# A change to a kernel

A Trainium2 kernel in raw Bass. Each change is traced through the code before it is run; then its result is given, and at the end why.

## The inputs

From the reference program:

~~~python
kernel_name = 'mk_adaln_d1_jaxref_r4_bd0e4c'
~~~

The reference program's inputs, by name, type and shape:

~~~text
L0_attn_hidden_states: float32 [4, 1024, 256]
L0_attn_Wq: float32 [256, 256]
L0_attn_Wk: float32 [256, 256]
L0_attn_Wv: float32 [256, 256]
L0_attn_Wg: float32 [256, 256]
L0_attn_Wo: float32 [256, 256]
L0_attn_lepe_w: float32 [256, 1, 5]
L0_attn_lepe_b: float32 [256]
L0_ffn_router_weight: float32 [32, 256]
L0_ffn_e_score_bias: float32 [32]
L0_ffn_gate_up_proj: float32 [32, 256, 256]
L0_ffn_down_proj: float32 [32, 256, 128]
L0_ffn_shared_gate_w: float32 [256, 256]
L0_ffn_shared_up_w: float32 [256, 256]
L0_ffn_shared_down_w: float32 [256, 256]
L0_c: float32 [4, 256]
L0_wmod: float32 [256, 1536]
~~~

## The kernel

This version passes the check below. Parts that the changes do not touch are left out, as marked.

~~~python
from contextlib import ExitStack
import numpy as np
import concourse.bass as bass
from concourse import mybir
F32 = mybir.dt.float32
I32 = mybir.dt.int32
U32 = mybir.dt.uint32
ALU = mybir.AluOpType
ACT = mybir.ActivationFunctionType
AX_X = mybir.AxisListType.X
PE, DVE, ACTE = mybir.EngineType.PE, mybir.EngineType.DVE, mybir.EngineType.Activation
P = 128
B, S, D = 4, 1024, 256
H, DK = 8, 32
HW = DK // 2
C = D // P
HC = H // C
VW = P + 2
TILES = S // P
HALF = 512
HALVES = S // HALF
# ... lines 22 to 24 left out
NT = T // P
TAPS = 5
PAD = TAPS // 2
E, I, TOPK = 32, 128, 6
# ... lines 29 to 31 left out
EPS = 1e-5
# ... lines 33 to 35 left out
RSQRT_SEED = float(0x5F3759DF)
ROW = D + 2 * E
REGION = T + P
# ... lines 39 to 49 left out
PART = TPH
PARTS = NT // PART
ORDER = [0, 1, PARTS - 2, PARTS - 1] + list(range(2, PARTS - 2))
BEFORE = 4
FULL = (T - S) * TOPK // P - E
assert FULL == BLOCKS // 2 and FULL % UNROLL == 0
def adaln_block_kernel(nc, x, w_q, w_k, w_v, w_g, w_o, lepe_w, lepe_b, w_router, e_bias, w_experts,
                       w_sg, w_su, w_sd, c_t, w_mod, rope_dim, consts, rank_consts, out):
    ctx = ExitStack()
    with ctx:
# ... lines 60 to 63 left out
        def sem(name):
            return ctx.enter_context(nc.semaphore(name))
# ... lines 66 to 68 left out
        ps_narrow = psum("ps_narrow", [P, 2, 512])
        ps_wide = psum("ps_wide", [P, 2, 2, 512])
        ps_kv = psum("ps_kv", [P, C, 512])
        x2 = sb("x2", [P, NT, D])
# ... lines 73 to 80 left out
        before = rcst[:, 0:P]
# ... lines 82 to 96 left out
        at = [0]
        def take(*shape, overlay=None, rows_=P):
            n = int(np.prod(shape))
            o = at[0] if overlay is None else overlay
            if overlay is None:
                at[0] += n
            assert o + n <= ARENA, (o, n)
            v = arena[0:rows_, o:o + n]
            if len(shape) == 2:
                v = v.rearrange("p (a b) -> p a b", a=shape[0])
            if len(shape) == 3:
                v = v.rearrange("p (a b c) -> p a b c", a=shape[0], b=shape[1])
            return v
        wall = take(E, WCOLS)
        wall_end = at[0]
        at[0] = 0
        fin = [[take(PART, D) for _ in range(TOPK)] for _ in range(FIN)]
        assert at[0] <= wall_end
        at[0] = 0
# ... lines 116 to 129 left out
        mod_col = take(2 * C, B)
        mod_bcol = take(2 * C)
# ... lines 132 to 134 left out
        xhat = take(TILES, D, overlay=turn_at)
        kt_at = at[0]
        kt = take(C, S)
        num = take(HALVES, C, HALF, overlay=kt_at)
        qt = take(C, S)
        gt = take(C, S)
        lepe_at = at[0]
        lepe = take(C, S)
        lepe_rows = take(TILES, D, overlay=lepe_at)
        vsum_h = take(C, HALVES)
# ... lines 145 to 149 left out
        h1_at = at[0]
        h1t = take(C, S)
        rden_x = take(TILES, P, overlay=h1_at, rows_=TILES * H)
        at[0] = max(at[0], wall_end)
        wr = take(C, E)
        h2t_at = at[0]
        h2t = take(C, S)
        yb = take(BUF, D, overlay=h2t_at)
        h2_at = at[0]
        h2 = take(TILES, D)
        wgu = take(4, DOWN, overlay=h2_at)
        hrow_at = at[0]
        hrow_odd = take(TILES, ROW)
        wmod = take(C, MOD, overlay=h2t_at)
        sc_b = take(C * B, P, overlay=h2t_at + C * MOD)
        assert C * MOD + C * B * P <= C * S + TILES * D
# ... lines 166 to 176 stand in the diff
        prob = take(TILES, E)
        psm = take(TILES)
        score = take(TILES, E + 2)
        left_at = at[0]
# ... lines 181 to 183 left out
        counted_at = at[0]
        counted = [take(TILES, LEAD + E) for _ in range(3)]
# ... lines 186 to 188 left out
        tab_of = [take(3, FULL, overlay=left_at, rows_=1), take(3, FULL, overlay=counted_at, rows_=1)]
        started = take(FULL, overlay=counted_at + 3 * FULL, rows_=E)
        assert left_at + 3 * FULL <= left_at + TILES * (E + 2) + TILES * 8
        routing_end, at[0] = at[0], routing_at
# ... lines 193 to 195 left out
        at[0] = max(at[0], routing_end)
        wsg = take(C, D)
        wsu = take(C, D)
        wsd = take(C, D)
        ring_at = at[0]
# ... lines 201 to 207 stand in the diff
        late = [take(C, HALF, overlay=LATE_AT + i * C * HALF) for i in range(3)]
# ... lines 209 to 215 stand in the diff
        dest = sb("dest", [P, BUF], U32)
        s_w_mod, s_w_proj, s_w = sem("s_modulation_in"), sem("s_projections_in"), sem("s_weights_in")
        s_x_first, s_x_rest = sem("s_x_first_in"), sem("s_x_rest_in")
        s_stored = sem("s_padding_block_and_h2_stored")
        s_scat = [sem(f"s_rows_scattered{b}") for b in range(B)]
        s_pad = sem("s_padding_written")
        s_wall = sem("s_experts_in")
        s_shared_in = sem("s_shared_weights_in")
        s_h2p = [sem(f"s_h2_part_in{i}") for i in range(PARTS)]
# ... lines 225 to 230 stand in the diff
        s_squares = [sem("s_squares1"), sem("s_squares2")]
        s_xhat = sem("s_xhat")
        s_tr = sem("s_transposed")
# ... lines 234 to 236 left out
        s_qk, s_qkread, s_vt, s_g = sem("s_qk_rotated"), sem("s_qk_read"), sem("s_vt_copied"), sem("s_g_copied")
# ... lines 238 to 245 left out
        s_o = sem("s_o_gated")
# ... lines 247 to 268 left out
        s_fin = [sem(f"s_outputs_in{i}") for i in range(PARTS)]
        s_fin_pe = [sem(f"s_outputs_in_for_tensor{i}") for i in range(PARTS)]
# ... lines 271 to 291 left out
        def _(sp):
            sp.dma_start(x2[:, 0:TILES, :], x_v[0]).then_inc(s_x_first, 16)
# ... lines 294 to 299 left out
            for b in range(1, B):
                sp.dma_start(x2[:, b * TILES:(b + 1) * TILES, :], x_v[b]).then_inc(s_x_rest, 16)
            sp.wait_ge(s_pad_row, 1)
            sp.dma_start(rows[E * REGION:E * REGION + P, :], pad_row[:]).then_inc(s_stored, 16)
            def keep_h2(b):
                sp.wait_ge(s_h2t, (b + 1) * PAIRS)
                for hf in range(HALVES):
                    sp.dma_start(h2_cols[b * HALVES + hf], h2t[:, :, hf * HALF:(hf + 1) * HALF]).then_inc(s_stored, 16)
# ... lines 308 to 313 left out
            sp.wait_ge(s_stored, 16 + 16 * (B - 1) * HALVES)
            sp.wait_ge(s_gp, B * HALVES)
            load_h2(0)
            sp.wait_ge(s_kv, B)
            sp.wait_ge(s_conv, B)
            for e in range(EARLY):
                sp.dma_start(wall[:, e], w_experts[:, e]).then_inc(s_wall, 16)
            sp.wait_ge(s_rdb, B * HALVES)
            load_h2(1)
            sp.wait_ge(s_x2, B * HALVES)
# ... lines 324 to 328 left out
            def write_padding(e):
                first = sp.value_load(pad_at[0:1, e:e + 1], min_val=0, max_val=E * REGION - P)
                sp.dma_start(rows[bass.ds(first, P), :], pad_row[:]).then_inc(s_pad, 16)
            def load_blocks(g, first_round):
                for u in range(BUF):
# ... lines 334 to 337 left out
                    sp.dma_start(xb[:, u, :], rows[bass.ds(at_row, P), :]).then_inc(s_xb[u], 16)
# ... lines 339 to 342 left out
            for b in range(B - 1):
                sp.wait_ge(s_scat[b], 16 * TILES * TOPK)
# ... lines 345 to 355 left out
            sp.wait_ge(s_scat[B - 1], 16 * TILES * TOPK)
# ... lines 357 to 364 left out
            for n in range(PARTS):
                if n >= FIN:
                    sp.wait_ge(s_res, n - FIN + 1)
                first = ORDER[n] * PART * P
# ... lines 369 to 371 left out
                if n in (1, 2):
                    sp.wait_ge(s_su, BEFORE + n)
                    load_h2(BEFORE + 1 + n)
        @block.gpsimd
        def _(pool):
            last_row = nc.gpsimd.to_reg(E * REGION - 1)
            last_out = nc.gpsimd.to_reg(OUT_ROWS - 1)
            def scatter_row(b, n):
                t, k = n // TOPK, n % TOPK
                nc.gpsimd.indirect_dma_start(rows, bass.IndirectOffsetOnAxis(ap=slots_i[b % 2][:, t, k:k + 1], axis=0),
                                             hrows[b % 2][:, t, :], None, bounds_check=last_row,
                                             oob_is_err=True).then_inc(s_scat[b], 16)
# ... lines 384 to 388 left out
            for j in range(BLOCKS):
# ... lines 390 to 392 left out
                nc.gpsimd.indirect_dma_start(outs, bass.IndirectOffsetOnAxis(ap=dest[:, u:u + 1], axis=0),
# ... lines 394 to 396 left out
                if j % 2 and n < TILES * TOPK:
                    scatter_row(B - 1, n)
        @block.scalar
        def _(act):
# ... lines 401 to 405 left out
            def norm_sums(norm, b, dump):
                for t in range(TILES):
                    if norm == 1 and t % TPH == 0:
                        act.wait_ge(s_x2, b * HALVES + t // TPH + 1)
                        alone(t // TPH)
                    elif t == 0:
                        alone(0)
                    last = nc.scalar.activation(dump[:, t:t + 1, :], x2[:, bass.ds(b * TILES + t, 1), :], ACT.Identity,
                                                scale=-1.0 / D, accum_out=neg_mean[norm][:, t:t + 1])
                last.then_inc(s_means[norm], 1)
                act.wait_ge(s_means[norm], b + 1)
                alone(2)
                for t in range(TILES):
                    last = nc.scalar.activation(dump[:, t:t + 1, :], x2[:, bass.ds(b * TILES + t, 1), :], ACT.Square,
                                                bias=neg_mean[norm][:, t:t + 1], accum_out=squares[norm][:, t:t + 1])
                last.then_inc(s_squares[norm], 1)
            def shared_silu(i):
                act.wait_ge(s_sg, i + 1)
# ... lines 424 to 431 stand in the diff
                    for c in range(C):
                        last = nc.scalar.activation(h1t[:, c, p * 2 * P:(p + 1) * 2 * P],
                                                    ps_narrow[:, p % 2, c * 2 * P:(c + 1) * 2 * P], ACT.Identity,
                                                    bias=mod_bcol[:, c:c + 1], scale=mod_bcol[:, C + c:C + c + 1])
# ... lines 436 to 441 left out
                def copy_vt(hf, slot):
                    act.wait_ge(s_vp, b * HALVES + hf + 1)
                    for c in range(C):
                        last = nc.scalar.activation(vt[:, c, PAD + hf * HALF:PAD + (hf + 1) * HALF], ps_wide[:, slot, c],
                                                    ACT.Identity, accum_out=vsum_h[:, c, hf:hf + 1])
                    last.then_inc(s_vt, 1)
                def copy_g(hf, slot):
                    act.wait_ge(s_gp, b * HALVES + hf + 1)
                    nc.scalar.copy(gt[:, :, hf * HALF:(hf + 1) * HALF], ps_wide[:, slot]).then_inc(s_g, 1)
                if isinstance(b, int) and b == 0:
                    act.wait_ge(s_bcol, 1)
                    for p in range(PAIRS):
# ... lines 454 to 469 stand in the diff
                    act.wait_ge(s_vt, b * HALVES + HALVES)
                    for c in range(C):
                        last = nc.scalar.activation(lepe[:, c], vt[:, c, 0:S], ACT.Identity, bias=lb[:, c:c + 1],
                                                    scale=lw[:, c, 0:1])
                    last.then_inc(s_tap, 1)
                    copy_g(1, 1)
                if back:
                    act.wait_ge(s_stored, 16 + (b - 1) * (16 * HALVES))
# ... lines 478 to 481 left out
                def copy_rows():
                    a = b - 1
                    if a >= 2:
                        act.wait_ge(s_scat[a - 2], 16 * TILES * TOPK)
                    nc.scalar.copy(hrows[a % 2][:, :, 0:D], h2).then_inc(s_hrow, 1)
# ... lines 487 to 489 left out
                if front:
                    for p in range(PAIRS - 1):
                        copy_kv(p)
                if back:
                    exponentials()
                if front:
                    copy_kv(PAIRS - 1)
                if back:
                    if not front:
# ... lines 499 to 504 stand in the diff
                        act.wait_ge(s_num, b * HALVES + hf + 1)
                        for m in range(C):
                            src = ps_kv[:, m] if hf else ps_wide[:, 1, m]
                            last = nc.scalar.activation(num[:, hf, m], src, ACT.Identity, bias=vsum[:, m:m + 1])
                        last.then_inc(s_numc, 1)
                if back and follows:
                    copy_rows()
                if follows:
                    act.wait_ge(s_bcol, b + 2)
# ... lines 514 to 516 left out
            for i in range(2, BEFORE):
# ... lines 518 to 528 left out
            def copy_weights(j, u, early):
# ... lines 530 to 532 left out
                nc.scalar.copy(wgu[:, u % 4:u % 4 + 1, :], wall[:, bass.ds(e, 1), 0:DOWN]).then_inc(s_wgu, 1)
            def steps(g, first, last):
                for u in range(UNROLL):
                    j = g * UNROLL + u
                    if not (last and u == UNROLL - 1):
                        copy_block(j + 1, u + 1, first and u == 0)
                    if not (last and u >= UNROLL - 3):
                        copy_weights(j + 3, u + 3, first and u == 0)
                    silu(j, u, first and u < 2)
            G = BLOCKS // UNROLL
            act.wait_ge(s_wall, 16 * E)
            act.wait_ge(s_sd, BEFORE)
            act.wait_ge(s_slot, B + 1)
# ... lines 546 to 554 left out
            def put_out(n):
                act.wait_ge(s_res, n + 1)
                tiles = slice(ORDER[n] * PART, (ORDER[n] + 1) * PART)
                act.dma_start(out_v[:, tiles, :], x2[:, tiles, :]).then_inc(s_out, 16)
# ... lines 559 to 565 stand in the diff
                put_out(n)
            act.wait_ge(s_out, 16 * PARTS)
        @block.tensor
        def _(pe):
# ... lines 570 to 572 left out
            for m in range(2 * C):
                for c in range(C):
                    last = mm(ps_narrow[:, 0, m * B:(m + 1) * B], wmod[:, c, m * P:(m + 1) * P], sc[:, c, :],
# ... lines 576 to 578 left out
            def mod_rows(b):
                if b:
                    pe.wait_ge(s_mod_row, b)
                else:
                    pe.wait_ge(s_cond_spread, 1)
                for n in range(2):
                    for c in range(C):
                        last = mm(ps_kv[:, n], sc_b[:, c * B + b, :], wmod[:, c, GATES + n * HALF:GATES + (n + 1) * HALF],
# ... lines 587 to 594 left out
            def shared_gate(i):
# ... lines 596 to 599 left out
                else:
                    pe.wait_ge(s_shared_in, 16 * len(SHARED_LOADS))
                    pe.wait_ge(s_x2, B * HALVES - 1)
                shared(wsg, i, 0, s_sg)
            def shared_up(i):
                if i:
                    pe.wait_ge(s_sm, i)
                else:
                    pe.wait_ge(s_x2, B * HALVES)
# ... lines 609 to 618 left out
            def count(late_half, ps):
                pe.wait_ge(s_slot, B + late_half)
# ... lines 621 to 637 left out
            def body(b, front, back, follows):
                def turn(src, ready, done, first, p):
                    pe.wait_ge(ready, first + p + 1)
# ... lines 641 to 645 left out
                def turn_kv(p):
                    for i in range(2):
                        k_row = ps_wide[:, p % 2, 0, i * D:(i + 1) * D].rearrange("p (c h n) -> p c h n", c=C, h=2)
                        v_row = ps_wide[:, p % 2, 1, i * D:(i + 1) * D].rearrange("p (c n) -> p c n", c=C)
                        cols = slice((2 * p + i) * P, (2 * p + i + 1) * P)
                        for c in range(C):
                            nc.tensor.transpose(k_row[:, :, c, :], kt[:, c, cols], ident)
                            last = nc.tensor.transpose(v_row[:, c], vt[:, c, slice(PAD + cols.start, PAD + cols.stop)], ident)
                    last.then_inc(s_kvt, 1)
                def project(w, rhs, hf, slot, done):
                    for m in range(C):
                        for c in range(C):
                            last = mm(ps_wide[:, slot, m], w[:, c, m * P:(m + 1) * P], rhs[:, c, hf * HALF:(hf + 1) * HALF],
# ... lines 659 to 665 left out
                                      wo_g[:, c, :], start=(c == 0), stop=(c == C - 1))
                    last.then_inc(s_wo, 1)
                def rank():
                    pe.wait_ge(s_mask, b)
# ... lines 670 to 676 stand in the diff
                        for p in range(PAIRS):
                            if p >= 2:
                                pe.wait_ge(s_h1, p - 1)
                            turn(xhat, s_xhat, s_tr, 0, p)
                    pe.wait_ge(s_h1, b * PAIRS + 2)
                    if later:
                        pe.wait_ge(s_x2, b * HALVES - 1)
                    project(wq, h1t, 0, 0, s_qkp)
                    if later:
                        pe.wait_ge(s_x2, b * HALVES)
                    project(wk, h1t, 0, 1, s_qkp)
                    if first:
# ... lines 689 to 693 left out
                    if first:
                        mod_rows(1)
                    pe.wait_ge(s_h1, b * PAIRS + 4)
                    pe.wait_ge(s_vt, b * HALVES + 1)
                    project(wq, h1t, 1, 0, s_qkp)
                    pe.wait_ge(s_g, b * HALVES + 1)
                    project(wk, h1t, 1, 1, s_qkp)
                    if first:
# ... lines 702 to 706 left out
                    if first:
                        mod_rows(3)
                if not front:
# ... lines 710 to 732 left out
                if front:
                    pe.wait_ge(s_qk, b * 4 + 4)
                    for p in range(PAIRS):
                        if p == 0:
                            pe.wait_ge(s_vt, b * HALVES + 2)
                        elif p == 1:
                            pe.wait_ge(s_g, b * HALVES + 2)
# ... lines 740 to 742 left out
                if front:
                    if first:
                        pe.wait_ge(s_mod_row, B)
# ... lines 746 to 751 left out
                if hurry:
                    rank()
                if front:
                    pe.wait_ge(s_kvm, b + 1)
                    if back:
# ... lines 757 to 762 left out
                if front:
                    def numerators(hf):
                        for m in range(C):
                            last = mm(ps_kv[:, m] if hf else ps_wide[:, 1, m], kvm[:, m, :],
                                      qt[:, m, hf * HALF:(hf + 1) * HALF], start=True, stop=True)
# ... lines 768 to 771 left out
                                      rden_x[:, hf * TPH:(hf + 1) * TPH, :], start=True, stop=True)
                        last.then_inc(s_rdb, 1)
                    numerators(0)
# ... lines 775 to 781 stand in the diff
                if not front:
                    shared_gate(2)
                    shared_down(1)
                    shared_up(2)
                if front:
                    pe.wait_ge(s_rdx, b + 1)
# ... lines 788 to 794 stand in the diff
                        pe.wait_ge(s_taken, b + 1)
                    if p >= 2:
                        pe.wait_ge(s_h1, (b + 1) * PAIRS + p - 1)
                    turn(xhat, s_xhat, s_tr, (b + 1) * PAIRS, p)
                if follows:
                    turn_next(0)
                    turn_next(1)
                if front:
# ... lines 803 to 809 stand in the diff
                    turn_next(3)
                if front:
                    pe.wait_ge(s_o, b * HALVES + 2)
                    project_out(1)
            rounds(pe, body)
            for i in range(2, BEFORE):
                if i + 1 < BEFORE:
                    shared_gate(i + 1)
                shared_down(i)
                if i + 1 < BEFORE:
# ... lines 820 to 828 left out
            def gate_up(j, u, early):
# ... lines 830 to 833 left out
                for half in range(2):
                    for c in range(C):
                        first = c * 2 * I + half * I
                        last = mm(ps_wide[:, 0, u % 2, half * P:(half + 1) * P], wgu[:, u % 4, first:first + I],
# ... lines 838 to 856 left out
            pe.wait_ge(s_sx, BEFORE)
# ... lines 858 to 870 left out
            for n in range(PARTS):
                i = BEFORE + n
                if i < PARTS:
# ... lines 874 to 883 left out
                if i < PARTS:
                    shared_down(i)
        @block.vector
        def _(dve):
            v = nc.vector
            linked = [0]
            def link(ins):
                ins.then_inc(s_link, 1)
                linked[0] += 1
# ... lines 893 to 913 stand in the diff
            for m in counted:
                v.memset(m[:, :, 0:LEAD], 0.0)
            v.memset(score[:, :, E:E + 2], SENTINEL).then_inc(s_slot, 1)
            v.memset(rden, 0.0).then_inc(s_taken, 1)
# ... lines 918 to 931 stand in the diff
            v.tensor_scalar(tok, tok0, -float(T), None, ALU.add)
            dve.wait_ge(s_w_proj, WAIT_PROJ)
            def mod_rows(b):
                dve.wait_ge(s_mod_sums, b + 2)
                for i in (0, 3):
# ... lines 937 to 939 left out
                    link(v.scalar_tensor_tensor(size, sign, -1.0, sign, ALU.mult, ALU.max))
                    v.tensor_scalar(size, size, GATE_MIN, None, ALU.max)
                    link(v.tensor_scalar(sign, sign, 0.0, 2.0, ALU.is_ge, ALU.mult))
                    link(v.scalar_tensor_tensor(mod_row[:, b, i, :], sign, -1.0, size, ALU.add, ALU.mult))
                v.tensor_copy(mod_row[:, b, 1, :], ps_kv[:, 0, D:2 * D])
                v.tensor_scalar(mod_row[:, b, 2, :], ps_kv[:, 1, 0:D], 1.0, None, ALU.add).then_inc(s_mod_row, 1)
            def gate_of(n):
                return mod_row[:, n * PART // TILES, 3:4, :].to_broadcast([P, PART, D])
            def shared_mid(i):
                dve.wait_ge(s_sgs, i + 1)
                dve.wait_ge(s_su, i + 1)
                v.tensor_tensor(mid[i], mid[i], ps_wide[:, 1], ALU.mult).then_inc(s_sm, 1)
            def shared_add(i):
                dve.wait_ge(s_sd, i + 1)
                by_tile = ps_kv[:].rearrange("p a (t d) -> p (a t) d", d=D)
                part = x2[:, ORDER[i] * PART:(ORDER[i] + 1) * PART, :]
                link(v.tensor_tensor(by_tile, by_tile, gate_of(ORDER[i]), ALU.mult))
                v.tensor_tensor(part, part, by_tile, ALU.add).then_inc(s_sx, 1)
            def body(b, front, back, follows):
                a = b - 1
                def rotate(hf, slot, n):
# ... lines 961 to 963 left out
                    if n > 1:
                        dve.wait_ge(s_qk, b * 4 + n - 1)
# ... lines 966 to 968 left out
                    v.tensor_tensor(turned, ps_wide[:, slot], rdim[:, 1:2, cols].to_broadcast([P, C, HALF]),
                                    ALU.mult).then_inc(s_qkread, 1)
                    dve.wait_ge(s_qkread, b * 4 + n)
                    if not is_q:
                        v.tensor_tensor(kt[:, 0, cols], straight[:, 0], turned[:, 1], ALU.subtract)
                        v.tensor_tensor(kt[:, 1, cols], straight[:, 1], turned[:, 0], ALU.add).then_inc(s_qk, 1)
# ... lines 975 to 979 left out
                    last.then_inc(s_qk, 1)
                def add_o(hf):
                    dve.wait_ge(s_wo, b * HALVES + hf + 1)
                    part = x2[:, bass.ds(b * TILES + hf * TPH, TPH), :]
                    v.tensor_tensor(part, part, ps_wide[:, hf].rearrange("p a (t d) -> p (a t) d", d=D), ALU.add).then_inc(s_x2, 1)
# ... lines 985 to 989 left out
                def choose():
# ... lines 991 to 1005 left out
                    for t in range(TILES):
                        last = v.tensor_tensor(seen[:, t + 1, :], seen[:, t, :], mask[:, t, :], ALU.add)
# ... lines 1008 to 1010 left out
                def take_ranks():
                    dve.wait_ge(s_rank, b)
                    v.tensor_tensor(comb, ps_narrow[:, 1, 0:TILES * E].rearrange("p (t e) -> p t e", e=E),
                                    base1[:, None, :].to_broadcast(wide), ALU.add).then_inc(s_taken, 1)
                    dve.wait_ge(s_taken, b + 1)
                    link(v.tensor_tensor(comb, comb, mask, ALU.mult))
                def slots():
                    if a >= 2:
                        dve.wait_ge(s_scat[a - 2], 16 * TILES * TOPK)
                    hrow, slot_i = hrows[a % 2], slots_i[a % 2]
                    v.tensor_copy(seen[:, 0, :], seen[:, TILES, :])
                    for t in range(TILES):
                        last = v.max(slot8[:, t, :], comb[:, t, :])
                    link(last)
                    v.tensor_scalar(slot_i[:, :, 0:TOPK], slot8[:, :, 0:TOPK], -1.0, None, ALU.add)
                    link(v.tensor_tensor(comb, prob, mask, ALU.mult))
                    link(v.tensor_reduce(psm, comb, AX_X, ALU.add))
                    link(v.tensor_scalar(psm, psm, NORM_MIN, None, ALU.max))
                    link(v.reciprocal(psm, psm))
                    v.tensor_tensor(hrow[:, :, D:D + E], comb, psm[:, :, None].to_broadcast(wide), ALU.mult)
                    for n, shift in enumerate(SHIFTS):
                        src, dst = counted[(n + 1) % 2 + 1 if n else 0], counted[n % 2 + 1]
                        link(v.tensor_tensor(dst[:, :, LEAD:], src[:, :, LEAD:], src[:, :, LEAD - shift:LEAD - shift + E], ALU.add))
                    link(v.scalar_tensor_tensor(hrow[:, :, D + E:ROW], dst[:, :, LEAD:], float(T),
# ... lines 1035 to 1047 stand in the diff
                def convolve(taps):
                    for j in taps:
                        for c in range(C):
                            last = v.scalar_tensor_tensor(lepe[:, c], vt[:, c, j:j + S], lw[:, c, j:j + 1], lepe[:, c],
                                                          ALU.mult, ALU.add)
# ... lines 1053 to 1057 left out
                first = isinstance(b, int) and b == 0
                if front:
                    rotate(0, 0, 1)
                    rotate(0, 1, 2)
                    if first:
# ... lines 1063 to 1070 stand in the diff
                    if first:
                        mod_rows(2)
                        mod_rows(3)
                if back:
                    modulate()
                if not front:
                    shared_mid(0)
                if front:
                    v.tensor_tensor(wo_g, wo, mod_row[:, bass.ds(b, 1), 0, :].to_broadcast([P, C, D]), ALU.mult).then_inc(s_wg, 1)
# ... lines 1080 to 1094 stand in the diff
                    dve.wait_ge(s_kv, b + 1)
                    for c in range(C):
                        v.tensor_tensor(kvm[:, c], ps_kv[:, c, 0:P], kv_mask, ALU.mult)
                        last = v.tensor_scalar(ksm[:, c], den_mask, ps_kv[:, c, P:P + 1], None, ALU.mult)
                    last.then_inc(s_kvm, 1)
                    if first:
                        norm_next()
                if hurry:
                    take_ranks()
                    slots()
                elif back:
                    choose()
                if front:
                    dve.wait_ge(s_den, b + 1)
                    den = rden[:, 0:TILES * H]
                    link(v.tensor_scalar(den, ps_narrow[:, 0, 0:TILES * H], float(S), None, ALU.add))
                    v.reciprocal(den, den).then_inc(s_rden, 1)
                    if first:
                        convolve(range(2, 3))
                    dve.wait_ge(s_rdt, b + 1)
                    v.tensor_tensor(rden_x, ps_narrow[0:TILES * H, 0:1, 0:P].to_broadcast([TILES * H, TILES, P]),
# ... lines 1116 to 1122 stand in the diff
                if back and not hurry:
                    take_ranks()
                if not front:
                    shared_mid(1)
                    slots()
                if front:
                    for hf in range(HALVES):
                        cols = slice(hf * HALF, (hf + 1) * HALF)
                        dve.wait_ge(s_numc, b * HALVES + hf + 1)
                        dve.wait_ge(s_rdb, b * HALVES + hf + 1)
                        v.tensor_tensor(num[:, hf], num[:, hf], ps_wide[:, hf], ALU.mult).then_inc(s_rdread, 1)
                        dve.wait_ge(s_rdread, b * HALVES + hf + 1)
                        if hf == 0:
                            dve.wait_ge(s_conv, b + 1)
                        link(v.tensor_tensor(num[:, hf], num[:, hf], lepe[:, :, cols], ALU.add))
# ... lines 1138 to 1152 stand in the diff
                if late_half:
                    link(v.tensor_tensor(pad_f[:], ps[0:1, 1, E:2 * E], base1[0:1, :], ALU.add))
                    v.tensor_scalar(pad_at[:], pad_f[:], -1.0, None, ALU.add).then_inc(s_table, 1)
                link(v.tensor_scalar(ei[:, 0:1], ps[0:E, 1, 0:1], float(P - 1 if late_half else 0), None, ALU.add))
# ... lines 1157 to 1162 left out
            def compare_blocks(late_half, ps):
                dve.wait_ge(s_end, late_half + 1)
                if late_half:
                    link(v.tensor_copy(ecol[:, 7:8], ps[0:E, 1, 1:2]))
                    link(v.tensor_tensor(ecol[:, 5:6], ecol[:, 7:8], ecol[:, 4:5], ALU.add))
                    v.tensor_scalar(started, block_no, ecol[:, 7:8], None, ALU.is_ge)
                    v.tensor_scalar(ended, block_no, ecol[:, 5:6], None, ALU.is_ge).then_inc(s_cmp, 1)
                else:
                    link(v.tensor_tensor(ecol[:, 1:2], ps[0:E, 1, 1:2], ecol[:, 0:1], ALU.add))
                    link(v.tensor_scalar(ecol[:, 2:3], ps[0:E, 1, 1:2], -1.0, float(FULL), ALU.mult, ALU.add))
# ... lines 1173 to 1175 left out
                    v.tensor_scalar(ecol[:, 6:7], ecol[:, 2:3], -1.0, None, ALU.mult)
            def make_table(late_half, ps):
                dve.wait_ge(s_find, late_half + 1)
                tab_f, to = tab_of[late_half], slice(late_half * FULL, (late_half + 1) * FULL)
                f_e, f_before = ps[0:1, 1, P:P + FULL], ps[0:1, 1, 2 * P:2 * P + FULL]
                v.tensor_scalar(table[:, 0, to], f_e, float(E - 1), None, ALU.min)
                link(v.scalar_tensor_tensor(tab_f[:, 0, :], f_before, -1.0, block_no[0:1, :], ALU.mult, ALU.add))
# ... lines 1183 to 1186 left out
            def middle(j, u, early):
# ... lines 1188 to 1190 left out
                v.tensor_tensor(hmid[:, u % 2, :], hsil[:, u % 2, :], ps_wide[:, 0, u % 2, P:2 * P], ALU.mult).then_inc(s_hm, 1)
            def weigh(j, e, n, u):
                if not (isinstance(n, int) and n == 0):
                    dve.wait_ge(s_put[u % BUF], n * 16)
                v.tensor_copy(dest[:, u % BUF:u % BUF + 1], xb[:, u % BUF, bass.ds(e + D + E, 1)]).then_inc(s_dest, 1)
                dve.wait_ge(s_y, j + 1)
                v.tensor_scalar(yb[:, u % BUF, :], ps_wide[:, 1, u % 2, 0:D], xb[:, u % BUF, bass.ds(e + D, 1)], None,
                                ALU.mult).then_inc(s_yc, 1)
# ... lines 1199 to 1227 left out
            def finish(n):
# ... lines 1229 to 1237 left out
                v.tensor_tensor(part, part, f[0], ALU.add).then_inc(s_res, 1)
# ... lines 1239 to 1245 left out
def kernel(**inputs):
# ... lines 1247 to 1263 left out
    scale = np.float32(DK ** -0.5)
# ... lines 1265 to 1298 left out
~~~

## The check

Each version is built for the chip and then run in the instruction-level simulator with its race detector on. The run must end, and the outputs must be finite and agree with the reference within bounds. A version can fail by a data race, a semaphore race, a deadlock, NaN or inf, wrong values, a read of memory that it has not written, or a refusal by the build. The simulator fills memory that was never written with NaN and refuses most reads of bytes that still belong to an earlier tile. The race detector takes semaphore waits and drains, with what follows from them, as order. Queue order serves between TensorE's matmuls and transposes, except in the row-tile case below; on another engine it does not order a compute instruction's write after an earlier compute instruction's read, whatever the distance. It also counts as data races, when nothing orders them, two engines on one PSUM bank and 32-partition quadrant, reads included; two matmuls from different row tiles of one tiling mode into one bank and quadrant; and two Pool instructions in which different Q7 cores both read or both write the same 16 partitions, the cores being counted from each operand's start partition. A wait on an engine's compute instruction covers its earlier compute instructions. Most reads of SBUF or PSUM bytes last written under another tensor's name are refused, padding included.

## Change 1, to the kernel above

~~~diff
--- before.py
+++ after.py
@@ -166,11 +166,10 @@
         gate_tmp = take(2, D, overlay=hrow_at)
         routing_at = at[0]
         ebias = take(E)
-        neg_mean = [take(TILES) for _ in range(2)]
-        squares = [take(TILES) for _ in range(2)]
-        rs_v = take(TILES)
-        rs_y = take(TILES)
-        rs_t = take(TILES)
+        neg_means, sq, rs_v, rs_y, rs_t = (take(2 * TILES) for _ in range(5))
+        of_norm = [slice(0, TILES), slice(TILES, 2 * TILES)]
+        neg_mean, squares = [neg_means[:, n] for n in of_norm], [sq[:, n] for n in of_norm]
+        shift = take(TILES)
         mx = take(TILES)
         logit_at = at[0]
         logit = take(TILES, E)
@@ -201,7 +200,7 @@
         xb = take(BUF, ROW)
         hrow_even = take(TILES, ROW, overlay=ring_at)
         assert BUF == TILES
-        at[0] = max(at[0], ring_at + 3 * C * HALF)
+        at[0] = max(at[0], ring_at + 2 * C * HALF)
         hrows = [hrow_even, hrow_odd]
         LATE_AT = h1_at - C * HALF
         LATE = E - LATE_AT // WCOLS
@@ -209,7 +208,8 @@
         after_rows = [take(C, HALF, overlay=hrow_at + i * C * HALF) for i in range(2)]
         shared_in = ([late[2], late[1]] + [h2t[:, :, hf * HALF:(hf + 1) * HALF] for hf in range(HALVES)] + after_rows * 2)
         mid = ([late[0], late[2]] + [take(C, HALF, overlay=h2_at + i * C * HALF) for i in range(2)]
-               + [take(C, HALF, overlay=ring_at + i * C * HALF) for i in range(3)] + [take(C, HALF, overlay=h2t_at)])
+               + [take(C, HALF, overlay=ring_at + i * C * HALF) for i in range(2)]
+               + [take(C, HALF, overlay=h2t_at + i * C * HALF) for i in range(2)])
         slots_i = [sb(f"slot_i{n}", [P, TILES, TOPK], U32) for n in range(2)]
         spare_v, spare_a = sb("spare_v", [P, 1]), sb("spare_a", [P, 4])
         s_spare = sem("s_spare_zeroed")
@@ -225,6 +225,7 @@
         s_out = sem("s_out_written")
         s_cond, s_mod_sums, s_cond_spread = sem("s_condition_silu"), sem("s_modulation_summed"), sem("s_condition_spread")
         s_mod_row, s_bcol = sem("s_mod_rows"), sem("s_batch_mod")
+        s_rs = sem("s_inverse_roots")
         s_pad_row = sem("s_pad_row")
         s_link = sem("s_dve_link")
         s_means = [sem("s_means1"), sem("s_means2")]
@@ -424,8 +425,17 @@
                 if i == 2:
                     act.wait_ge(s_hrow, B + 1)
                 nc.scalar.activation(mid[i], ps_wide[:, 0], ACT.Silu).then_inc(s_sgs, 1)
+            def first_norm(b):
+                act.wait_ge(s_rs, b + 1)
+                act.wait_ge(s_qk, b * 4)
+                for t in range(TILES):
+                    last = nc.scalar.activation(xhat[:, t:t + 1, :], x2[:, b * TILES + t:b * TILES + t + 1, :], ACT.Identity,
+                                                bias=shift[:, t:t + 1], scale=rs_y[:, t:t + 1])
+                    if t % 2:
+                        last.then_inc(s_xhat, 1)
             act.wait_ge(s_x_first, 16)
             norm_sums(0, 0, lepe_rows)
+            first_norm(0)
             def body(b, front, back, follows):
                 def copy_h1(b, p):
                     act.wait_ge(s_tr, b * PAIRS + p + 1)
@@ -454,16 +464,17 @@
                         copy_h1(0, p)
                 if back:
                     act.wait_ge(s_hrow, b)
+                    if follows:
+                        act.wait_ge(s_mod_row, B)
+                        norm_sums(0, b + 1, h2)
                     norm_sums(1, b - 1, h2)
                 if not front:
                     shared_silu(0)
                 if front:
                     copy_vt(0, 0)
                     copy_g(0, 1)
-                if follows:
+                if follows and not back:
                     act.wait_ge(s_x_rest, 16 * (B - 1))
-                    if b:
-                        act.wait_ge(s_o, b * HALVES)
                     norm_sums(0, b + 1, lepe_rows)
                 if front:
                     copy_vt(1, 0)
@@ -499,6 +510,8 @@
                         shared_silu(1)
                     if not follows:
                         copy_rows()
+                if follows:
+                    first_norm(b + 1)
                 if front:
                     act.wait_ge(s_vsum, b + 1)
                     for hf in range(HALVES):
@@ -559,7 +572,7 @@
             act.wait_ge(s_yc, BLOCKS)
             for n in range(PARTS):
                 if BEFORE + n < PARTS:
-                    if BEFORE + n == PARTS - 1:
+                    if BEFORE + n == PARTS - 2:
                         for u in range(BUF):
                             act.wait_ge(s_put[u], 16 * ROUNDS)
                     shared_silu(BEFORE + n)
@@ -670,7 +683,7 @@
                     mm(ps_narrow[:, 1, 0:TILES * E], before, mask, start=True, stop=False)
                     mm(ps_narrow[:, 1, 0:TILES * E], ones, seen[:, 0:TILES, :], start=False, stop=True).then_inc(s_rank, 1)
                 first = isinstance(b, int) and b == 0
-                hurry = front and back and not follows
+                hurry, tabled = front and back, front and back and not follows
                 if front:
                     later = not first
                     if first:
@@ -775,7 +788,7 @@
                     pe.wait_ge(s_rden, b + 1)
                     nc.tensor.transpose(ps_narrow[:, 0, 0:P], rden, ident).then_inc(s_rdt, 1)
                     numerators(1)
-                if hurry:
+                if tabled:
                     count(0, ps_narrow)
                 if back and not hurry:
                     rank()
@@ -788,7 +801,7 @@
                     broadcast(0)
                     pe.wait_ge(s_numc, b * HALVES + 1)
                     broadcast(1)
-                if hurry:
+                if tabled:
                     starts(0, ps_narrow)
                 def turn_next(p):
                     if p == 1 and back:
@@ -803,7 +816,7 @@
                     pe.wait_ge(s_wg, b + 1)
                     pe.wait_ge(s_o, b * HALVES + 1)
                     project_out(0)
-                if hurry:
+                if tabled:
                     find(0, ps_narrow)
                 if follows:
                     turn_next(2)
@@ -893,21 +906,23 @@
                 dve.wait_ge(s_link, linked[0])
             def alone():
                 v.memset(spare_v[:], 0.0)
-            def inverse_roots(norm, b):
-                dve.wait_ge(s_squares[norm], b + 1)
-                link(v.tensor_scalar(rs_v, squares[norm], 1.0 / D, EPS, ALU.mult, ALU.add))
-                link(v.tensor_scalar(rs_y.bitcast(I32), rs_v.bitcast(I32), -0.5, RSQRT_SEED, ALU.mult, ALU.add))
-                for _ in range(4):
-                    link(v.tensor_tensor(rs_t, rs_y, rs_y, ALU.mult))
-                    link(v.scalar_tensor_tensor(rs_t, rs_t, -0.5, rs_v, ALU.mult, ALU.mult))
-                    link(v.scalar_tensor_tensor(rs_y, rs_t, 1.5, rs_y, ALU.add, ALU.mult))
-            def first_norm(b):
-                for t in range(TILES):
-                    last = v.tensor_scalar(xhat[:, t:t + 1, :], x2[:, bass.ds(b * TILES + t, 1), :], neg_mean[0][:, t:t + 1],
-                                           rs_y[:, t:t + 1], ALU.add, ALU.mult)
-                    if t % 2:
-                        last.then_inc(s_xhat, 1)
-                v.tensor_copy(mod_bcol[:, :, None], mod_col[:, :, bass.ds(b, 1)]).then_inc(s_bcol, 1)
+            def inverse_roots(first, second):
+                if first is not None:
+                    dve.wait_ge(s_squares[0], first + 1)
+                if second is not None:
+                    dve.wait_ge(s_squares[1], second + 1)
+                both = slice(0 if first is not None else TILES, 2 * TILES if second is not None else TILES)
+                var, y, tmp = rs_v[:, both], rs_y[:, both], rs_t[:, both]
+                link(v.tensor_scalar(var, sq[:, both], 1.0 / D, EPS, ALU.mult, ALU.add))
+                link(v.tensor_scalar(y.bitcast(I32), var.bitcast(I32), -0.5, RSQRT_SEED, ALU.mult, ALU.add))
+                for _ in range(3):
+                    link(v.tensor_tensor(tmp, y, y, ALU.mult))
+                    link(v.scalar_tensor_tensor(tmp, tmp, -0.5, var, ALU.mult, ALU.mult))
+                    link(v.scalar_tensor_tensor(y, tmp, 1.5, y, ALU.add, ALU.mult))
+                if first is not None:
+                    v.tensor_tensor(shift, neg_mean[0], rs_y[:, of_norm[0]], ALU.mult).then_inc(s_rs, 1)
+            def batch_columns(b):
+                v.tensor_copy(mod_bcol[:, :, None], mod_col[:, :, b:b + 1]).then_inc(s_bcol, 1)
             v.memset(spare_a[:], 0.0).then_inc(s_spare, 1)
             link(v.memset(pad_row[:], 0.0))
             v.memset(seen[:, 0, :], 0.0)
@@ -918,14 +933,14 @@
             v.memset(vt[:, :, 0:PAD], 0.0)
             v.memset(vt[:, :, PAD + S:PAD + S + PAD], 0.0)
             v.memset(v_sb[:, :, :, P:VW], 1.0).then_inc(s_hrow, 1)
-            inverse_roots(0, 0)
+            inverse_roots(0, None)
             dve.wait_ge(s_cond, 1)
             v.tensor_copy(sc_b, sc.rearrange("p c b -> p (c b)")[:, :, None].to_broadcast([P, C * B, P])).then_inc(s_cond_spread, 1)
             dve.wait_ge(s_mod_sums, 1)
             v.tensor_copy(mod_col[:, 0:C, :], ps_narrow[:, 0, 0:C * B].rearrange("p (m b) -> p m b", b=B))
             link(v.tensor_scalar(mod_col[:, C:2 * C, :], ps_narrow[:, 0, C * B:2 * C * B].rearrange("p (m b) -> p m b", b=B),
                                  1.0, None, ALU.add))
-            first_norm(0)
+            batch_columns(0)
             dve.wait_ge(s_w, WAIT_W)
             v.tensor_scalar(pad_row[:, D + E:ROW], pad_no.to_broadcast([P, E]), float(OUT_ROWS - T), None,
                             ALU.add).then_inc(s_pad_row, 1)
@@ -1035,13 +1050,14 @@
                                                 tok[:, :, None].to_broadcast(wide), ALU.mult, ALU.add))
                     v.tensor_scalar(tok, tok, float(S), None, ALU.add).then_inc(s_slot, 1)
                 def center():
+                    dve.wait_ge(s_means[1], b)
                     for t in range(TILES):
                         last = v.scalar_tensor_tensor(h2[:, t:t + 1, :], x2[:, bass.ds(a * TILES + t, 1), :],
                                                       neg_mean[1][:, t:t + 1], mod_row[:, bass.ds(a, 1), 2, :], ALU.add, ALU.mult)
                     link(last)
                 def modulate():
                     for t in range(TILES):
-                        last = v.scalar_tensor_tensor(h2[:, t:t + 1, :], h2[:, t:t + 1, :], rs_y[:, t:t + 1],
+                        last = v.scalar_tensor_tensor(h2[:, t:t + 1, :], h2[:, t:t + 1, :], rs_y[:, TILES + t:TILES + t + 1],
                                                       mod_row[:, bass.ds(a, 1), 1, :], ALU.mult, ALU.add)
                         if t % 2:
                             last.then_inc(s_h2, 1)
@@ -1063,8 +1079,8 @@
                         mod_rows(0)
                         mod_rows(1)
                 if back:
-                    inverse_roots(1, a)
                     center()
+                    inverse_roots(b + 1 if follows else None, a)
                 if front:
                     rotate(1, 0, 3)
                     rotate(1, 1, 4)
@@ -1080,15 +1096,15 @@
                     dve.wait_ge(s_tap, b + 1)
                     v.tensor_tensor(vsum, vsum_h[:, :, 0], vsum_h[:, :, 1], ALU.add).then_inc(s_vsum, 1)
                     convolve(range(1, 2) if first else range(1, TAPS))
-                hurry = front and back and not follows
+                hurry, tabled = front and back, front and back and not follows
                 if back:
                     softmax()
                 if hurry:
                     choose()
                 def norm_next():
-                    inverse_roots(0, b + 1)
-                    dve.wait_ge(s_qk, b * 4 + 4)
-                    first_norm(b + 1)
+                    if first:
+                        inverse_roots(b + 1, None)
+                    batch_columns(b + 1)
                 if follows and not first:
                     norm_next()
                 if front:
@@ -1116,7 +1132,7 @@
                                     tile_mask[:, :, None].to_broadcast([TILES * H, TILES, P]), ALU.mult).then_inc(s_rdx, 1)
                     if first:
                         convolve(range(3, TAPS))
-                if hurry:
+                if tabled:
                     count_blocks(0, ps_narrow)
                 if not front:
                     shared_add(0)
@@ -1138,15 +1154,13 @@
                         if hf == 0:
                             dve.wait_ge(s_g, b * HALVES + HALVES)
                         v.tensor_tensor(num[:, hf], num[:, hf], gt[:, :, cols], ALU.mult).then_inc(s_o, 1)
-                        if hurry and hf == 0:
+                        if tabled and hf == 0:
                             compare_blocks(0, ps_narrow)
                 if front:
                     add_o(0)
-                    if hurry:
+                    if tabled:
                         make_table(0, ps_narrow)
                     add_o(1)
-                if back and follows:
-                    slots()
             def count_blocks(late_half, ps):
                 dve.wait_ge(s_cnt, late_half + 1)
                 ei = ecol_i[:, 2 * late_half:2 * late_half + 2]
~~~

### Trace

1. Hunks in order.
 - Arena: rs_v, rs_y, rs_t, neg_means and sq become 2*TILES wide, and `shift` is new.
 - Ring: the reserve falls to 2*C*HALF. `mid` takes two pieces at ring_at and two at h2t_at.
 - Semaphore: `s_rs` is new.
 - Scalar: `first_norm` moves here. It writes xhat from x2, shift and rs_y. `norm_sums(0, b + 1, h2)` now runs in back rounds with follows, before `norm_sums(1, b - 1, h2)`. `first_norm(b + 1)` comes after exponentials and copy_kv.
 - Scalar tail: the s_put wait moves to PARTS - 2.
 - Tensor: `hurry` widens to front and back, and `tabled` keeps the old meaning.
 - Vector: `inverse_roots(first, second)` covers both norms with 3 Newton rounds and writes shift. `batch_columns` is new. `center` gets `dve.wait_ge(s_means[1], b)` and runs before inverse_roots. modulate reads the upper half of rs_y. The trailing `slots()` is removed.

2. Shapes and space. TILES = 8. The old small tiles took 2*8 + 2*8 + 3*8 = 56 floats, and the new ones take 5*16 + 8 = 88. That adds 32 floats per partition, 128 bytes, possibly absorbed by the max calls. In the ring, xb takes BUF*ROW = 8*320 = 2560 floats, above 2*2*512 = 2048, so the reserve no longer binds. The late `mid` list has 2 + 2 + 2 + 2 = 8 entries. PARTS is NT // TPH = 32/4 = 8, so every index exists. The last two overlay h2t at 0 and at C*HALF = 1024, inside h2t's C*S = 2048. The ring pieces cover floats 0..2047 of it.

3. Static indices. `x2[:, b * TILES + t:...]` and `mod_col[:, :, b:b + 1]` need an integer b. `s_scat[a - 2]` is a Python list index and `linked[0]` is a build-time count, so b is an integer on these engines. The slices are legal.

4. s_rs counts. Does each wait have an increment?
 - The preamble `inverse_roots(0, None)` gives 1, and `first_norm(0)` waits for 1.
 - Round 0 `norm_next` calls inverse_roots(1, None), giving 2, and `first_norm(1)` waits for 2.
 - Round 1 calls inverse_roots(2, 0), giving 3. Round 2 calls inverse_roots(3, 1), giving 4. `first_norm(2)` and `first_norm(3)` wait for 3 and 4.
 - Round 3 has follows false, so first is None and nothing is incremented.
 The counts agree.

5. Can round 1 deadlock? Scalar waits s_hrow, then s_mod_row >= 4, which round 0's mod_rows(0..3) supply. It then runs norm_sums(0, 2, h2) and norm_sums(1, 0, h2). The latter waits s_x2 >= 1 and 2, met by round 0's add_o. Vector's inverse_roots(2, 0) waits s_squares[0] >= 3 and s_squares[1] >= 1, both from those calls. `first_norm(2)` waits s_qk >= 8, from rotations 3 and 4 of round 1, which come before softmax on Vector. No cycle shows in the printed lines.

6. Are rs_y and shift overwritten while Scalar still reads them? Round 1's inverse_roots follows rotate(0, 0, 1). That rotation needs batch 1's projections, which wait s_h1, whose copies wait s_tr, whose transposes wait s_xhat. The first two pairs lead only to s_h1 >= b*PAIRS + 2. The later tiles of first_norm precede the h1 copies in Scalar's stream, and a wait on a compute instruction covers the engine's earlier compute ones. Those h1 copies are issued after first_norm, so its reads are covered.

7. Now `center`. Before the change, Vector ran `inverse_roots(1, a)` first, whose wait was `dve.wait_ge(s_squares[norm], b + 1)`. That increment sits on the last Square of the norm, so every dump write had finished. Now the body reads `center()` and then `inverse_roots(b + 1 if follows else None, a)`, and center starts with `dve.wait_ge(s_means[1], b)`. In round 1 that is s_means[1] >= 1.

8. What does Scalar do after that increment? In norm_sums(1, 0, h2) the mean pass ends with `last.then_inc(s_means[norm], 1)`. Then comes `act.wait_ge(s_means[norm], b + 1)`, which is 1, then alone(2), then eight instructions `nc.scalar.activation(dump[:, t:t + 1, :], ..., ACT.Square, ...)`. The dump is h2, from the call `norm_sums(1, b - 1, h2)`. So one increment releases both sides. Scalar writes h2[:, 0..7, :] with squares, and Vector writes the same h2[:, 0..7, :] with `v.scalar_tensor_tensor(h2[:, t:t + 1, :], ...)`.

9. Does anything else order them? On Vector before center in round 1 there are rotate(0, 0, 1) and rotate(0, 1, 2), which wait for batch 1's projections. Those depend on s_h1 copies made in the previous Scalar round and on s_x2, both before this Square pass. mod_rows runs only in round 0. On Scalar, the Square pass is preceded by s_hrow, s_mod_row, s_x2 and its own s_means; none of them waits for center. `alone` touches the small spare tile in its visible Vector form; its Scalar body is left out, but it takes an index only and sits before the Squares. The wait on s_squares[1] comes after center, so it orders inverse_roots and modulate but not center's writes.

10. Are the two really the same bytes? Both name `h2 = take(TILES, D)`, tile t, the full D columns and all partitions. The overlap is total. On real timing a Square after center's tile t would also destroy the centred row, and modulate would scale a square. The values could therefore be wrong too, but the conflict is two unordered writes. The last round (not front) has the same pair, with no rotation ahead of it.

11. Remaining places, briefly. Three Newton steps from the magic seed leave errors near fp32 rounding. `(x - mean)*r` equals x*r + shift with shift = neg_mean*r, so the algebra holds. rs_v, rs_y and rs_t upper halves are written only when second is given, and modulate reads TILES + t after that. slots() now runs earlier, under hurry, in rounds 1 and 2, after take_ranks. `copy_rows` on Scalar writes columns 0:D of hrows and slots writes D:ROW, so they are disjoint. batch_columns rewrites mod_bcol in round b after rotation 4, whose projections need all h1 copies of b.

12. Weighing. The centre write against the Square dump on h2, first met in round 1, has no ordering wait on any schedule. Wrong values would be a consequence of the same overlap, and the race detector meets it first. No build refusal or deadlock appears in the visible lines. The forecast is a data race on h2 between Scalar's second pass and Vector's center.

Verdict before the run: it fails with a data race (chance of passing: 3 in 100).

### Result

The version failed with a data race.

~~~text
PsumBankConflict: PSUM bank conflict (core 0): PE WRITE(ps_narrow) and the earlier DVE READ(ps_narrow) both use PSUM bank 0, partitions 0-31, and nothing orders them: the earlier instruction is DVE instruction #26 and engine PE is only synchronized with DVE instructions through #23.
Prior Instruction I-11440 : DVE TensorScalarPtr out=[dt.float32@arena_set+10828:[[38608, 128], [1, 8]]] in=[dt.float32@ps_narrow_set+8:[[1024, 128], [1, 8]], 1] op0=AluOpType.add reverse0=False op1=AluOpType.bypass reverse1=False apply_transpose=False is_tensor_scalar_addr=False is_scalar_tensor_tensor=False is_tensor_tensor_scan=False negate_second_output=False  update:S[s_dve_link]++1
Current Instruction I-6568 :  PE Matmult wait:S[s_xhat]>=1 out=[dt.float32@ps_narrow_set:[[1024, 128], [1, 128]]] in=[dt.float32@cst_set:[[524, 128], [1, 128]], dt.float32@arena_set+10840:[[38608, 128], [1, 128]]] start_tensor_calc=True stop_tensor_calc=True is_transpose=True tile_size=(128, 128) tile_position=(0, 0) 
~~~

## Trying a fix

The PE matmult waits for s_xhat >= 1 and writes 128 columns of ps_narrow bank 0, the first turn of xhat. The earlier DVE instruction #26 is the preamble's add of 1.0 into mod_col[:, C:2 * C, :], 8 columns read from that bank. PE knows DVE only through #23, the write of shift that raises s_rs; the sc_b and mod_col copies and the add follow as #24 to #26. Formerly DVE wrote xhat after those reads. Moving first_norm to Scalar lost that order. PE must wait for the reads: s_bcol >= 1 comes from batch_columns(0), behind the linked add. Waiting at the first turn leaves Scalar free to normalise. The same missing order, at h2, is in steps 7 to 10: center needs s_squares[1], not s_means[1].

~~~diff
--- before.py
+++ after.py
@@ -688,4 +688,5 @@
                     later = not first
                     if first:
+                        pe.wait_ge(s_bcol, 1)
                         for p in range(PAIRS):
                             if p >= 2:
@@ -1051,5 +1052,5 @@
                     v.tensor_scalar(tok, tok, float(S), None, ALU.add).then_inc(s_slot, 1)
                 def center():
-                    dve.wait_ge(s_means[1], b)
+                    dve.wait_ge(s_squares[1], b)
                     for t in range(TILES):
                         last = v.scalar_tensor_tensor(h2[:, t:t + 1, :], x2[:, bass.ds(a * TILES + t, 1), :],
~~~

s_bcol >= 1 puts both ps_narrow reads before the first turn. It needs s_mod_sums >= 1, from matmuls ahead of the body, so no cycle appears. In round b, s_squares[1] reaches b after the last Square, so center follows every dump into h2 and still precedes inverse_roots; no later DVE result feeds that pass. The remaining risk is another order lost by the moved normalisation or earlier slots(), in lines left out. Chance of passing: 77 in 100.

The patched version failed with a data race.

~~~text
RaceCondition: Single-core race (core 0)
WRITE(arena) without proper synchronization with prior op WRITE(arena) which is Activation instruction #100, but this WRITE is only synchronized with Activation instructions through #98.
Prior Instruction I-3646 : ACT Activation out=[dt.float32@arena_set+26688:[[38608, 128], [1, 256]], dt.float32@arena_set+31344:[[38608, 128], [1, 1]]] in=[dt.float32@x2_set+4096:[[8192, 128], [1, 256]], dt.float32@arena_set+31328:[[38608, 128], [1, 1]], 1, 0] func=ActivationFunctionType.Square 
Current Instruction I-3656 : ACT Activation out=[dt.float32@arena_set+26688:[[38608, 128], [1, 256]], dt.float32@arena_set+31336:[[38608, 128], [1, 1]]] in=[dt.float32@x2_set:[[8192, 128], [1, 256]], 0, -0.00390625, 0] func=ActivationFunctionType.Identity 
Prior Instruction Traceback:
  File
~~~

### A second try, on top of the first

The PSUM fault and the center race do not show again; another fault that the PSUM fault hid appears. The prior Square, Activation #100, reads x2 at 4096, tile 16, so it is batch 2 of norm 0, with bias from arena 31328 and its dump at arena 26688, h2 tile 0. The current Identity reads x2 at 0, batch 0, sums into 31336, the norm 1 mean, and dumps at 26688 too. That is round 1: norm_sums(0, 2, h2) ends with Squares, and norm_sums(1, 0, h2) starts with no wait on them; Scalar is synchronized only through #98. The change gave both calls one dump. A completion wait is needed between them: s_squares[0] counts batches 0 to b + 1, so b + 2. It covers all eight tiles and the first call's alone(2) in every such round.

~~~diff
--- before.py
+++ after.py
@@ -468,4 +468,5 @@
                         act.wait_ge(s_mod_row, B)
                         norm_sums(0, b + 1, h2)
+                        act.wait_ge(s_squares[0], b + 2)
                     norm_sums(1, b - 1, h2)
                 if not front:
~~~

The last norm 0 Square of batch b + 1 raises s_squares[0] to b + 2: one from the preamble, one from round 0, one per round after. Scalar's own earlier work supplies it, so the wait cannot deadlock. It orders the Squares before every norm 1 write to h2. The change kept norm 0's dump off h2 in round 0. The main remaining risk is a later race around slots() or xhat in left-out lines. Chance of passing: 74 in 100.

The patched version passed the check.

The run confirms the patched version as a whole in the simulator; it was not run on a chip. The last patch cures the fault: Scalar's Squares of norm 0 finish before norm 1 writes h2. In the printed code this order protects no value: nothing reads either dump, and `center()` rewrites all of h2 after `s_squares[1]`, which covers both passes. The wait settles a race that the check refuses. The first try's center wait gives up the head start over the Square pass, and no run tested it alone. The second try's "the center race do not show again" overstates: no run had reported that race.

## Why change 1 failed

The rule that decides the first fault, from the checker and the PSUM page, is that two engines on one bank and quadrant need an order, reads included. Before the change Vector's own `first_norm(0)` came after the reads of the sums and raised `s_xhat`, so that wait covered them.

The second fault falls under the checker's rule on queue order, which among compute instructions serves only between TensorE's matmuls and transposes, except in the row-tile case: two Scalar compute writes of the same bytes need a completion wait or a drain between them. Before the change norm 0 dumped into `lepe_rows` and norm 1 into `h2`.

A chip could be harmed by the first fault as well: no semaphore holds PE until those reads are done, so the page's collision error can arise, or the sums at columns 8 to 15 are overwritten before they are read. Not run there.

The trace in hindsight. The outcome was reached by a wrong cause. Steps 7 to 9 chose the Square dump into `h2` against `center()`; the first run reported a PSUM bank conflict instead.

Step 12 is false in "the race detector meets it first". Its "first met in round 1" holds for the `h2` pair, but the run stopped before that round, in the preamble and batch 0's first transpose. Step 4 counted `s_rs` correctly but did not ask what the old `s_xhat` increment had covered.

Step 5 listed `norm_sums(0, 2, h2)` and `norm_sums(1, 0, h2)` one after the other, but looked only for a deadlock and not at their common dump, which the second run reported.

The overlap with `center()` stands in the printed code, though no run reported it. The patched version closes it with `dve.wait_ge(s_squares[1], b)`. Step 9 rested in part on the left-out Scalar `alone`.

To carry over. When a producer moves to another engine and keeps its semaphore, list the earlier work of the old engine that the semaphore's waiters relied on, PSUM reads of a bank they then overwrite above all. When two passes come to share a dump, look for a completion wait or a drain between them, on one engine too.
